# A change to a kernel

A Trainium2 kernel in Tile for eight cores. Each change is traced through the code before it is run; then its result is given, and at the end why.

## The inputs

From the reference program:

~~~python
kernel_name = 'mk_early_fusion_d1_tok_img512_r4_610bca'
~~~

The reference program's inputs, by name, type and shape, before any split over the cores:

~~~text
x: bfloat16 [64, 3, 96, 96]
txt: bfloat16 [64, 77, 128]
L0_tok_W_main: bfloat16 [64, 768]
L0_tok_b_main: bfloat16 [64]
L0_tok_W_sx: bfloat16 [16, 768]
L0_tok_b_sx: bfloat16 [16]
L0_tok_W_sy: bfloat16 [16, 768]
L0_tok_b_sy: bfloat16 [16]
L0_tok_ln_g: bfloat16 [128]
L0_tok_ln_b: bfloat16 [128]
L0_attn_Wq: bfloat16 [128, 512]
L0_attn_Wkv: bfloat16 [128, 1024]
L0_attn_Wo: bfloat16 [512, 128]
L0_attn_bo: bfloat16 [128]
L0_ffn_gate_w: bfloat16 [16, 128]
L0_ffn_expert_bias: bfloat16 [16]
L0_ffn_shared_gate_up: bfloat16 [256, 128]
L0_ffn_shared_down: bfloat16 [128, 128]
L0_ffn_expert_gate_up: bfloat16 [16, 256, 128]
L0_ffn_expert_down: bfloat16 [16, 128, 128]
~~~

## The kernel

This version passes the check below. Lines that stand in the diff are not repeated here, as marked.

~~~python
from concourse import mybir
import concourse.bass as bass
# ... lines 3 to 8 stand in the diff
S = 113
NI = 36
NT = 77
H4 = 4 * S
EPS = 1e-5
def input_shard_spec():
    return {"x": (CORES, None, None, None), "txt": (CORES, None, None)}
def kernel(tc, ins, outs):
# ... lines 17 to 59 stand in the diff
        nc.sync.dma_start_transpose(out=gwT[:], in_=ins["L0_ffn_gate_w"][:, :])
        nc.sync.dma_start_transpose(out=guT[:, :, 4096:4352], in_=ins["L0_ffn_shared_gate_up"][:, :])
# ... lines 62 to 302 stand in the diff
                inc = cc.remote_dma_broadcast_einops(every[hf][:], mine[hf][:], remote_sem=recv, repeat="R p f -> S p R f")
                cc.wait_inc(recv, inc, acquire=[every[hf][:]])
            nc.sync.dma_start(out=out.rearrange("(r g b) s d -> g r (b s) d", g=2, b=4)[hf].rearrange("r (p j) d -> p r (j d)", j=4),
                              in_=every[hf][:])
~~~

## The check

Each version is built for the chip and then run in the instruction-level simulator with its race detector on. The run must end, and the outputs must be finite and agree with the reference within bounds. A version can fail by a data race, a semaphore race, a deadlock, NaN or inf, wrong values, a read of memory that it has not written, or a refusal by the build. The simulator fills memory that was never written with NaN and refuses most reads of bytes that still belong to an earlier tile. Tile gives a tile its slot at its first write; tiles of one tag take their slots in the order in which the code first writes them, while other ready work may be reordered; a deadlock over slots is found when the kernel is built.

## Change 1, to the kernel above

~~~diff
--- before.py
+++ after.py
@@ -3,6 +3,7 @@
 ALU = mybir.AluOpType
 ACT = mybir.ActivationFunctionType
 BF = mybir.dt.bfloat16
+HF = mybir.dt.float16
 F32 = mybir.dt.float32
 AX = mybir.AxisListType
 CORES = ("core_a", "core_b", "hbm")
@@ -17,43 +18,47 @@
     nc = tc.nc
     V, A, P, T = nc.vector, nc.scalar, nc.gpsimd, nc.tensor
     out = outs[0]
-    with tc.sbuf_pool(name="cst", bufs=1) as cst, tc.sbuf_pool(name="wk", bufs=2) as wk:
-        A.preload_act_table_set("natural_log_exp_and_others")
+    with tc.sbuf_pool(name="cst", bufs=1) as cst, tc.sbuf_pool(name="wk", bufs=2) as wk, \
+            tc.psum_pool(name="ps", bufs=1) as ps:
+        mm = lambda shape, dt, name: ps.tile(shape, dt, name=name, tag="mm", bufs=2)
+        pair = lambda tag, name, rows=128: ps.tile([rows, 2, 512], F32, name=name, tag=tag)
         xs = cst.tile([96, 3, 8, 96], BF, name="xs")
-        for h in range(12):
-            eng = nc.sync if h % 2 == 0 else nc.scalar
-            eng.dma_start(out=xs[h * 8:(h + 1) * 8], in_=ins["x"][:, :, h * 8:(h + 1) * 8, :])
-        hT = cst.tile([128, 8, S], BF, name="hT")
-        txT = cst.tile([128, 1, 616], BF, name="txT")
-        txs = cst.tile([128, 1, 16], BF, name="txs")
-        txf = ins["txt"].rearrange("b s d -> (b s) d")
-        nc.sync.dma_start_transpose(out=txT[:, :, 0:608], in_=txf[0:608, :])
-        nc.sync.dma_start_transpose(out=txs[:], in_=txf[600:616, :])
+        xsrc = ins["x"].rearrange("b c (h p) w -> c h b (p w)", p=8)
+        xeng = [nc.sync, nc.scalar, nc.gpsimd]
+        txs = cst.tile([NT, 8, 128], BF, name="txs")
         wst = cst.tile([128, 48, 16], BF, name="wst")
-        P.memset(wst[:], 0.0)
+        V.memset(wst[64:96], 0.0)
+        P.dma_start(out=txs[:], in_=ins["txt"].rearrange("b s d -> s b d"))
+        for c in range(3):
+            dst = xs[:, c].rearrange("q p w -> q (p w)")
+            xeng[c].dma_start(out=dst, in_=xsrc[c])
         wsx = ins["L0_tok_W_sx"].rearrange("o (c x) -> o c x", x=16)
         wsy = ins["L0_tok_W_sy"].rearrange("o (c x) -> o c x", x=16)
-        nc.scalar.dma_start(out=wst[0:64], in_=ins["L0_tok_W_main"].rearrange("o (c x) -> o c x", x=16))
+        nc.sync.dma_start(out=wst[0:64], in_=ins["L0_tok_W_main"].rearrange("o (c x) -> o c x", x=16))
         nc.scalar.dma_start(out=wst[64:80, :, 8:16], in_=wsx[:, :, 0:8])
         nc.scalar.dma_start(out=wst[80:96, :, 0:8], in_=wsx[:, :, 8:16])
-        nc.scalar.dma_start(out=wst[96:112], in_=wsy[:, :, :])
-        nc.scalar.dma_start(out=wst[112:128], in_=wsy[:, :, :])
+        nc.sync.dma_start(out=wst[96:128], in_=wsy.unsqueeze(0).to_broadcast([2, 16, 48, 16]))
+        wq = cst.tile([128, 512], BF, name="wq")
+        wkv = cst.tile([128, 1024], BF, name="wkv")
+        wo = cst.tile([128, 4, 128], BF, name="wo")
+        nc.sync.dma_start(out=wkv[:], in_=ins["L0_attn_Wkv"][:, :])
+        nc.scalar.dma_start(out=wq[:], in_=ins["L0_attn_Wq"][:, :])
+        A.preload_act_table_set("natural_log_exp_and_others")
         vecb = cst.tile([128, 4], BF, name="vecb")
         col = lambda n: ins[n].rearrange("(o u) -> o u", u=1)
+        idf = cst.tile([128, 128], F32, name="idf")
+        P.memset(idf[:], 0.0)
+        P.affine_select(out=idf[:], in_=idf[:], compare_op=ALU.not_equal, fill=1.0, base=0,
+                        pattern=[[-1, 128]], channel_multiplier=1)
         P.dma_start(out=vecb[0:64, 0:1], in_=col("L0_tok_b_main"))
-        P.dma_start(out=vecb[64:80, 0:1], in_=col("L0_tok_b_sx"))
-        P.dma_start(out=vecb[80:96, 0:1], in_=col("L0_tok_b_sx"))
-        P.dma_start(out=vecb[96:112, 0:1], in_=col("L0_tok_b_sy"))
-        P.dma_start(out=vecb[112:128, 0:1], in_=col("L0_tok_b_sy"))
+        P.dma_start(out=vecb[64:96, 0:1], in_=col("L0_tok_b_sx").unsqueeze(0).to_broadcast([2, 16, 1]))
+        P.dma_start(out=vecb[96:128, 0:1], in_=col("L0_tok_b_sy").unsqueeze(0).to_broadcast([2, 16, 1]))
         P.dma_start(out=vecb[:, 1:2], in_=col("L0_tok_ln_g"))
         P.dma_start(out=vecb[:, 2:3], in_=col("L0_tok_ln_b"))
         P.dma_start(out=vecb[:, 3:4], in_=col("L0_attn_bo"))
-        wq = cst.tile([128, 512], BF, name="wq")
-        wkv = cst.tile([128, 1024], BF, name="wkv")
-        wo = cst.tile([128, 4, 128], BF, name="wo")
-        nc.sync.dma_start(out=wq[:], in_=ins["L0_attn_Wq"][:, :])
-        nc.sync.dma_start(out=wkv[:], in_=ins["L0_attn_Wkv"][:, :])
         nc.sync.dma_start(out=wo[:], in_=ins["L0_attn_Wo"].rearrange("(c p) d -> p c d", p=128))
+        ebias = cst.tile([S, 16], BF, name="ebias")
+        nc.sync.dma_start(out=ebias[:], in_=ins["L0_ffn_expert_bias"].rearrange("(u e) -> u e", u=1).to_broadcast([S, 16]))
         gwT = cst.tile([128, 1, 16], BF, name="gwT")
         guT = cst.tile([128, 1, 17 * 256], BF, name="guT")
         dnT = cst.tile([128, 1, 17 * 128], BF, name="dnT")
@@ -62,241 +67,331 @@
         nc.sync.dma_start_transpose(out=dnT[:, :, 2048:2176], in_=ins["L0_ffn_shared_down"][:, :])
         nc.sync.dma_start_transpose(out=guT[:, :, 0:4096], in_=ins["L0_ffn_expert_gate_up"].rearrange("e f d -> (e f) d"))
         nc.sync.dma_start_transpose(out=dnT[:, :, 0:2048], in_=ins["L0_ffn_expert_down"].rearrange("e f d -> (e f) d"))
-        ebias = cst.tile([S, 16], BF, name="ebias")
-        nc.sync.dma_start(out=ebias[:], in_=ins["L0_ffn_expert_bias"].rearrange("(u e) -> u e", u=1).to_broadcast([S, 16]))
-        idf = cst.tile([128, 128], F32, name="idf")
-        P.memset(idf[:], 0.0)
-        P.affine_select(out=idf[:], in_=idf[:], compare_op=ALU.not_equal, fill=1.0, base=0,
-                        pattern=[[-1, 128]], channel_multiplier=1)
-        idb = cst.tile([128, 128], BF, name="idb")
-        V.tensor_copy(idb[:], idf[:])
-        cm = cst.tile([128, 128], BF, name="cm")
-        V.tensor_scalar(cm[:], idf[:], -1.0 / 128, None, ALU.add)
-        om = cst.tile([128, 128], BF, name="om")
-        V.memset(om[:], 1.0 / 128)
-        ones = cst.tile([128, 128], BF, name="ones")
-        V.memset(ones[:], 1.0)
-        epsc = cst.tile([128, 1], F32, name="epsc")
-        V.memset(epsc[:], EPS)
-        vec = cst.tile([128, 4], F32, name="vec")
-        V.tensor_copy(vec[:], vecb[:])
-        vsb = cst.tile([S, 8, 8, 65], BF, name="vsb")
-        V.memset(vsb[:, :, :, 64:65], 1.0)
         selfW = cst.tile([128, 3, 2, 128], BF, name="selfW")
         nX = cst.tile([128, 3, 2, 64], BF, name="nX")
         nY = cst.tile([128, 3, 64], BF, name="nY")
         P.memset(selfW[:], 0.0)
         P.memset(nX[:], 0.0)
         P.memset(nY[:], 0.0)
-        hnT = cst.tile([128, 8, S], BF, name="hnT")
-        h2T = cst.tile([128, 8, S], BF, name="h2T")
-        xnT = cst.tile([128, 8, S], BF, name="xnT")
-        qT = cst.tile([128, 4, 8, S], BF, name="qT")
-        kT = cst.tile([128, 4, 8, S], BF, name="kT")
+        om = cst.tile([128, 128], BF, name="om")
+        V.memset(om[:], 1.0 / 128)
+        epsc = cst.tile([128, 1], F32, name="epsc")
+        V.memset(epsc[:], EPS)
+        idb = cst.tile([128, 128], BF, name="idb")
+        V.tensor_copy(idb[:], idf[:])
+        cm = cst.tile([128, 128], BF, name="cm")
+        V.tensor_scalar(cm[:], idf[:], -1.0 / 128, None, ALU.add)
+        vsb = cst.tile([S, 8, 8, 65], HF, name="vsb")
+        P.memset(vsb[:, :, :, 64:65], 1.0)
+        idh = cst.tile([128, 128], HF, name="idh")
+        P.tensor_copy(idh[:], idf[:])
+        sel = cst.tile([8, 8, S], BF, name="sel")
+        P.tensor_copy(sel[:], idf[0:8, 0:8].unsqueeze(2).to_broadcast([8, 8, S]))
+        hT = cst.tile([128, 8, S], HF, name="hT")
+        hnT = cst.tile([128, 8, S], HF, name="hnT")
+        h2T = cst.tile([128, 8, S], HF, name="h2T")
+        xnT = cst.tile([128, 8, S], HF, name="xnT")
+        qT = cst.tile([128, 4, 8, S], HF, name="qT")
+        kT = cst.tile([128, 4, 8, S], HF, name="kT")
         oT = cst.tile([128, 4, 8, S], BF, name="oT")
         XT = cst.tile([128, 3, 2, 288], BF, name="XT")
-        def ln_core(pool, src, n, dst, gcol=None, bcol=None, view=lambda t: t):
-            cen = pool.tile([128, 512], F32, name="cen", tag="mm", bufs=2)
-            T.matmul(cen[:, 0:n], cm[:], src, start=True, stop=True)
+        def ln_rs(cen, n, mk, bias=0.0):
             sq = wk.tile([128, 512], BF, name="sq", tag="sq")
-            A.activation(sq[:, 0:n], cen[:, 0:n], ACT.Square)
-            var = pool.tile([128, 512], F32, name="var", tag="mm", bufs=2)
+            A.activation(sq[:, 0:n], cen, ACT.Square, bias=bias)
+            var = mk("var")
             T.matmul(var[:, 0:n], om[:], sq[:, 0:n], start=True, stop=True)
             rs = wk.tile([128, 512], F32, name="rs", tag="rs")
             A.activation(rs[:, 0:n], var[:, 0:n], ACT.Ln, bias=epsc[:])
             A.activation(rs[:, 0:n], rs[:, 0:n], ACT.Exp, scale=-0.5)
-            if gcol is None:
-                V.tensor_tensor(dst, view(cen[:, 0:n]), view(rs[:, 0:n]), ALU.mult)
-            else:
-                t = wk.tile([128, 512], BF, name="lnt", tag="lnt")
-                V.scalar_tensor_tensor(t[:, 0:n], cen[:, 0:n], gcol, rs[:, 0:n], ALU.mult, ALU.mult)
-                V.tensor_scalar(dst, t[:, 0:n], bcol, None, ALU.add)
-        with tc.psum_pool(name="ps", bufs=1) as ps:
-            P.tensor_copy(txT[:, 0, 608:616], txs[:, 0, 8:16])
-            txv = txT[:, 0, :].rearrange("p (b s) -> p b s", b=8)
-            P.tensor_copy(hT[:, :, NI:S], txv)
-            for hf in range(2):
-                ln_core(ps, txT[:, 0, hf * 308:(hf + 1) * 308], 308, hnT[:, hf * 4:(hf + 1) * 4, NI:S],
-                        view=lambda t: t.rearrange("p (b s) -> p b s", b=4))
-            wt = ps.tile([128, 3, 2, 128], BF, name="wt", tag="mm", bufs=2)
-            for k in range(6):
-                T.transpose(wt[:, k // 2, k % 2, :], wst[:, k * 8:(k + 1) * 8, :].rearrange("p a b -> p (a b)"), idb[:])
-            V.tensor_copy(selfW[:, :, :, 0:96], wt[:, :, :, 0:96])
-            V.tensor_copy(selfW[:, :, 1, 96:112], wt[:, :, 0, 96:112])
-            V.tensor_copy(selfW[:, :, 0, 112:128], wt[:, :, 1, 112:128])
-            V.tensor_copy(nX[:, :, :, 0:16], wt[:, :, :, 80:96])
-            V.tensor_copy(nX[:, :, :, 48:64], wt[:, :, :, 64:80])
-            V.tensor_copy(nY[:, :, 0:16], wt[:, :, 1, 96:112])
-            V.tensor_copy(nY[:, :, 48:64], wt[:, :, 0, 112:128])
-            for c in range(3):
-                xp = ps.tile([128, 6, 12, 8], BF, name="xp", tag="sc", bufs=3)
-                xr = wk.tile([96, 6, 8, 16], BF, name="xr", tag="xr", bufs=3)
-                V.tensor_copy(xr[:].rearrange("p w y x -> p y w x"), xs[:, c].rearrange("p y (w x) -> p y w x", x=16))
-                for w in range(6):
-                    T.transpose(xp[:, w].rearrange("p a b -> p (a b)"), xr[:, w].rearrange("p y x -> p (y x)"), idb[0:96, 0:96])
-                dst = XT[:, c].rearrange("p s (w h b) -> p w h s b", w=6, h=6)
-                src = xp[:].rearrange("p w (h s) b -> p w h s b", s=2)
-                for s in range(2):
-                    o = dst[:, :, :, s, :]
-                    i = src[:, :, :, s, :]
-                    if s == 0:
-                        V.tensor_copy(o, i)
-                    else:
-                        A.activation(o, i, ACT.Copy)
-            tok = ps.tile([128, 512], F32, name="tok", tag="mm", bufs=2)
-            k = 0
-            for c in range(3):
-                for s in range(2):
-                    T.matmul(tok[:, 0:288], selfW[:, c, s, :], XT[:, c, s, :], start=(k == 0), stop=False, skip_group_check=True)
-                    k += 1
-            tv = tok[:, 0:288].rearrange("p (w h b) -> p w h b", w=6, h=6)
-            for c in range(3):
-                for s in range(2):
-                    T.matmul(tok[64:96, 0:240], nX[:, c, s, 0:32], XT[:, c, s, 48:288], start=False, stop=False, skip_group_check=True)
-                    T.matmul(tok[64:96, 48:288], nX[:, c, s, 32:64], XT[:, c, s, 0:240], start=False, stop=False, skip_group_check=True)
-                xv = XT[:, c].rearrange("p s (w h b) -> p s w h b", w=6, h=6)
-                T.matmul(tv[96:128, :, 0:5, :], nY[:, c, 0:32], xv[:, 0, :, 1:6, :], start=False, stop=False, skip_group_check=True)
-                T.matmul(tv[96:128, :, 1:6, :], nY[:, c, 32:64], xv[:, 1, :, 0:5, :], start=False, stop=(c == 2), skip_group_check=True)
-            tokb = wk.tile([128, 288], BF, name="tokb", bufs=1)
-            A.activation(tokb[:], tok[:, 0:288], ACT.Identity, bias=vec[:, 0:1])
-            hI = wk.tile([128, 288], BF, name="hI", bufs=1)
-            ln_core(ps, tokb[:], 288, hI[:], gcol=vec[:, 1:2], bcol=vec[:, 2:3])
-            perm = lambda t: t.rearrange("p (w h b) -> p b h w", w=6, h=6)
-            for b2 in range(8):
-                pass
-            P.tensor_copy(hT[:, :, 0:NI].rearrange("p b (h w) -> p w h b", h=6), hI[:].rearrange("p (w h b) -> p w h b", w=6, h=6))
-            cen = ps.tile([128, 512], F32, name="cen", tag="mm", bufs=2)
-            T.matmul(cen[:, 0:288], cm[:], hI[:], start=True, stop=True)
-            sq = wk.tile([128, 512], BF, name="sq", tag="sq")
-            A.activation(sq[:, 0:288], cen[:, 0:288], ACT.Square)
-            var = ps.tile([128, 512], F32, name="var", tag="mm", bufs=2)
-            T.matmul(var[:, 0:288], om[:], sq[:, 0:288], start=True, stop=True)
-            rs = wk.tile([128, 512], F32, name="rs", tag="rs")
-            A.activation(rs[:, 0:288], var[:, 0:288], ACT.Ln, bias=epsc[:])
-            A.activation(rs[:, 0:288], rs[:, 0:288], ACT.Exp, scale=-0.5)
+            return rs
+        mk_mm = lambda name: mm([128, 512], F32, name)
+        tp = mm([128, 8, 78], BF, "tp")
+        for b in range(8):
+            T.transpose(tp[:, b, 0:NT], txs[:, b, :], idb[0:NT, 0:NT])
+        V.tensor_copy(hT[:, :, NI:S], tp[:, :, 0:NT])
+        wt = mm([128, 3, 2, 128], BF, "wt")
+        for k in range(6):
+            T.transpose(wt[:, k // 2, k % 2, :], wst[:, k * 8:(k + 1) * 8, :].rearrange("p a b -> p (a b)"), idb[:])
+        A.activation(selfW[:, :, :, 0:96], wt[:, :, :, 0:96], ACT.Copy)
+        V.tensor_copy(selfW[:, :, 1, 96:112], wt[:, :, 0, 96:112])
+        V.tensor_copy(selfW[:, :, 0, 112:128], wt[:, :, 1, 112:128])
+        V.tensor_copy(nX[:, :, :, 0:16], wt[:, :, :, 80:96])
+        V.tensor_copy(nX[:, :, :, 48:64], wt[:, :, :, 64:80])
+        V.tensor_copy(nY[:, :, 0:16], wt[:, :, 1, 96:112])
+        V.tensor_copy(nY[:, :, 48:64], wt[:, :, 0, 112:128])
+        for c in range(3):
+            xr = wk.tile([96, 6, 8, 16], BF, name="xr", tag="xr", bufs=3)
+            V.tensor_copy(xr[:].rearrange("p w y x -> p y w x"), xs[:, c].rearrange("p y (w x) -> p y w x", x=16))
+            xp = ps.tile([128, 6, 12, 8], BF, name="xp", tag=("s1", "s2", "o")[c])
             for w in range(6):
-                V.tensor_tensor(hnT[:, :, 0:NI].rearrange("p b (h w) -> p w h b", h=6)[:, w],
-                                cen[:, w * 48:(w + 1) * 48].rearrange("p (h b) -> p h b", h=6),
-                                rs[:, w * 48:(w + 1) * 48].rearrange("p (h b) -> p h b", h=6), ALU.mult)
-            gdr = [nc.dram_tensor("gdr%d" % i, [16, H4], BF) for i in range(2)]
-            Gb = [cst.tile([128, 16, H4], BF, name="Gb%d" % i) for i in range(2)]
-            for hf in range(2):
-                bs = slice(hf * 4, hf * 4 + 4)
-                hn = hnT[:, bs, :].rearrange("p b s -> p (b s)")
-                for c in range(4):
-                    qp = ps.tile([128, 512], F32, name="qp", tag="mm", bufs=2)
-                    T.matmul(qp[:, 0:H4], wq[:, c * 128:(c + 1) * 128], hn, start=True, stop=True)
-                    A.activation(qT[:, c, bs, :].rearrange("p b s -> p (b s)"), qp[:, 0:H4], ACT.Copy, scale=0.125)
-                    kp = ps.tile([128, 512], F32, name="kp", tag="mm", bufs=2)
-                    T.matmul(kp[:, 0:H4], wkv[:, c * 128:(c + 1) * 128], hn, start=True, stop=True)
-                    V.tensor_copy(kT[:, c, bs, :].rearrange("p b s -> p (b s)"), kp[:, 0:H4])
-                for b in range(hf * 4, hf * 4 + 4):
-                    vp = ps.tile([S, 512], F32, name="vp", tag="mm", bufs=2)
-                    T.matmul(vp[:], hnT[:, b, :], wkv[:, 512:1024], start=True, stop=True)
-                    A.activation(vsb[:, b, :, 0:64], vp[:].rearrange("p (h d) -> p h d", h=8), ACT.Copy)
-                for b in range(hf * 4, hf * 4 + 4):
-                    s1 = ps.tile([S, 2, 512], F32, name="s1", tag="sc", bufs=3)
-                    for c in range(4):
-                        for p in range(2):
-                            r = slice(p * 64, p * 64 + 64)
-                            T.matmul(s1[:, p, c * S:(c + 1) * S], qT[r, c, b, :], kT[r, c, b, :], start=True, stop=True)
-                    nm = wk.tile([S, 2, 4], BF, name="nm", tag="nm")
-                    V.tensor_reduce(nm[:], s1[:, :, 0:H4].rearrange("p a (c k) -> p a c k", c=4), AX.X, ALU.max, negate=True)
-                    dg = wk.tile([S, 2, 4, S], BF, name="dg", tag="dg")
-                    P.tensor_tensor(dg[:].rearrange("p a c q -> p (a c) q"),
-                                    idb[0:S, 0:S].unsqueeze(1).to_broadcast([S, 8, S]),
-                                    nm[:].rearrange("p a c -> p (a c)").unsqueeze(2).to_broadcast([S, 8, S]), ALU.mult)
-                    s2 = ps.tile([S, 2, 512], F32, name="s2", tag="sc", bufs=3)
-                    for c in range(4):
-                        for p in range(2):
-                            r = slice(p * 64, p * 64 + 64)
-                            T.matmul(s2[:, p, c * S:(c + 1) * S], kT[r, c, b, :], qT[r, c, b, :], start=(c == 0), stop=False, skip_group_check=True)
-                    for p in range(2):
-                        T.matmul(s2[:, p, 0:H4], ones[0:S, 0:S], dg[:, p].rearrange("p c q -> p (c q)"), start=False, stop=True, skip_group_check=True)
-                    pt = wk.tile([S, 2, H4], BF, name="pt", tag="pt")
-                    A.activation(pt[:], s2[:, :, 0:H4], ACT.Exp)
-                    o = ps.tile([S, 2, 512], F32, name="o", tag="sc", bufs=3)
-                    for c in range(4):
-                        for p in range(2):
-                            T.matmul(o[:, p, c * 65:(c + 1) * 65], pt[:, p, c * S:(c + 1) * S], vsb[:, b, 2 * c + p, :], start=True, stop=True)
-                    ov = o[:, :, 0:260].rearrange("p a (c d) -> p a c d", c=4)
-                    rc = wk.tile([S, 2, 4], F32, name="rc", tag="rc")
-                    V.reciprocal(rc[:], ov[:, :, :, 64])
-                    on = wk.tile([S, 4, 2, 64], BF, name="on", tag="on")
-                    for p in range(2):
-                        V.tensor_tensor(on[:, :, p, :], ov[:, p, :, 0:64], rc[:, p, :].unsqueeze(2).to_broadcast([S, 4, 64]), ALU.mult)
-                    ot = ps.tile([128, 4, 114], BF, name="ot", tag="mm", bufs=2)
-                    for c in range(4):
-                        T.transpose(ot[:, c, 0:S], on[:, c].rearrange("p a d -> p (a d)"), idb[0:S, 0:S])
-                    A.activation(oT[:, :, b, :], ot[:, :, 0:S], ACT.Copy)
-                ap_ = ps.tile([128, 512], F32, name="ap_", tag="mm", bufs=2)
-                for c in range(4):
-                    T.matmul(ap_[:, 0:H4], wo[:, c, :], oT[:, c, bs, :].rearrange("p b s -> p (b s)"), start=(c == 0), stop=(c == 3))
-                h2 = h2T[:, bs, :].rearrange("p b s -> p (b s)")
-                V.scalar_tensor_tensor(h2, ap_[:, 0:H4], vec[:, 3:4], hT[:, bs, :].rearrange("p b s -> p (b s)"), ALU.add, ALU.add)
-                ln_core(ps, h2, H4, xnT[:, bs, :].rearrange("p b s -> p (b s)"))
-                lg = ps.tile([S, 4, 16], F32, name="lg", tag="mm", bufs=2)
-                for j in range(4):
-                    T.matmul(lg[:, j, :], xnT[:, hf * 4 + j, :], gwT[:, 0, :], start=True, stop=True)
-                ex = wk.tile([S, 4, 16], F32, name="ex")
-                A.activation(ex[:], lg[:], ACT.Exp, scale=-1.0)
-                V.tensor_scalar(ex[:], ex[:], 1.0, None, ALU.add)
-                af = wk.tile([S, 4, 16], F32, name="af")
-                V.reciprocal(af[:], ex[:])
-                rsc = wk.tile([S, 4, 16], F32, name="rsc")
-                V.tensor_tensor(rsc[:], af[:], ebias[:].unsqueeze(1).to_broadcast([S, 4, 16]), ALU.add)
-                m8 = wk.tile([S, 4, 8], F32, name="m8")
-                for j in range(4):
-                    V.max(m8[:, j, :], rsc[:, j, :])
-                gt = wk.tile([S, 4, 16], F32, name="gt")
-                V.tensor_tensor(gt[:], rsc[:], m8[:, :, 2:3].to_broadcast([S, 4, 16]), ALU.is_ge)
-                V.tensor_tensor(gt[:], gt[:], af[:], ALU.mult)
-                gs = wk.tile([S, 4], F32, name="gs")
-                V.tensor_reduce(gs[:], gt[:], AX.X, ALU.add)
-                V.tensor_scalar(gs[:], gs[:], 1e-9, None, ALU.add)
-                gr = wk.tile([S, 4], F32, name="gr")
-                V.reciprocal(gr[:], gs[:])
-                gb = wk.tile([S, 4, 16], BF, name="gb")
-                V.tensor_tensor(gb[:], gt[:], gr[:].unsqueeze(2).to_broadcast([S, 4, 16]), ALU.mult)
-                gtp = ps.tile([16, 4, 114], BF, name="gtp", tag="mm", bufs=2)
-                for j in range(4):
-                    T.transpose(gtp[:, j, 0:S], gb[:, j, :], idb[0:S, 0:S])
-                gts = wk.tile([16, H4], BF, name="gts")
-                V.tensor_copy(gts[:].rearrange("p (j s) -> p j s", j=4), gtp[:, :, 0:S])
-                nc.sync.dma_start(out=gdr[hf][:, :], in_=gts[:])
-                for q4 in range(4):
-                    nc.sync.dma_start(out=Gb[hf][:, q4 * 4:q4 * 4 + 4, :],
-                                      in_=gdr[hf][q4 * 4:q4 * 4 + 4, :].unsqueeze(0).to_broadcast([128, 4, H4]))
+                T.transpose(xp[:, w].rearrange("p a b -> p (a b)"), xr[:, w].rearrange("p y x -> p (y x)"), idb[0:96, 0:96])
+            dst = XT[:, c].rearrange("p s (b h w) -> p s w h b", w=6, h=6)
+            src = xp[:].rearrange("p w (h s) b -> p s w h b", s=2)
+            V.tensor_copy(dst[:, 0], src[:, 0])
+            A.activation(dst[:, 1], src[:, 1], ACT.Copy)
+        vec = cst.tile([128, 4], F32, name="vec")
+        P.tensor_copy(vec[:], vecb[:])
+        gcm = cst.tile([128, 128], HF, name="gcm")
+        P.tensor_scalar(gcm[:], cm[:], vec[:, 1:2], None, ALU.mult)
+        tok = mm([128, 512], F32, "tok")
+        k = 0
+        for c in range(3):
+            for s in range(2):
+                T.matmul(tok[:, 0:288], selfW[:, c, s, :], XT[:, c, s, :], start=(k == 0), stop=False, skip_group_check=True)
+                k += 1
+        tx = tok[:, 0:288].rearrange("p (r w) -> p r w", w=6)
+        ty = tok[:, 0:288].rearrange("p (b r) -> p b r", b=8)
+        for c in range(3):
+            xx = XT[:, c].rearrange("p s (r w) -> p s r w", w=6)
+            xy = XT[:, c].rearrange("p s (b r) -> p s b r", b=8)
+            T.matmul(tx[64:96, :, 0:5], nX[:, c, 0, 0:32], xx[:, 0, :, 1:6], start=False, stop=False, skip_group_check=True)
+            T.matmul(ty[96:128, :, 0:30], nY[:, c, 0:32], xy[:, 0, :, 6:36], start=False, stop=False, skip_group_check=True)
+            T.matmul(tx[64:96, :, 1:6], nX[:, c, 0, 32:64], xx[:, 0, :, 0:5], start=False, stop=False, skip_group_check=True)
+            T.matmul(ty[96:128, :, 6:36], nY[:, c, 32:64], xy[:, 1, :, 0:30], start=False, stop=False, skip_group_check=True)
+            T.matmul(tx[64:96, :, 0:5], nX[:, c, 1, 0:32], xx[:, 1, :, 1:6], start=False, stop=False, skip_group_check=True)
+            T.matmul(tx[64:96, :, 1:6], nX[:, c, 1, 32:64], xx[:, 1, :, 0:5], start=False, stop=(c == 2), skip_group_check=True)
+        cb = mm([128, 4], F32, "cb")
+        T.matmul(cb[:, 0:1], cm[:], vecb[:, 2:3], start=True, stop=True)
+        cbv = cst.tile([128, 1], F32, name="cbv")
+        V.tensor_copy(cbv[:], cb[:, 0:1])
+        tokb = wk.tile([128, 288], HF, name="tokb", bufs=1)
+        A.activation(tokb[:], tok[:, 0:288], ACT.Identity, bias=vec[:, 0:1])
+        cen = mk_mm("cen")
+        T.matmul(cen[:, 0:288], cm[:], tokb[:], start=True, stop=True)
+        rs = ln_rs(cen[:, 0:288], 288, mk_mm)
+        t1 = wk.tile([128, 288], HF, name="t1", bufs=1)
+        V.tensor_tensor(t1[:], cen[:, 0:288], rs[:, 0:288], ALU.mult)
+        P.tensor_scalar(hT[:, :, 0:NI], t1[:].rearrange("p (b r) -> p b r", b=8), vec[:, 1:2], vec[:, 2:3], ALU.mult, ALU.add)
+        cen = mk_mm("cen")
+        T.matmul(cen[:, 0:288], gcm[:], t1[:], start=True, stop=True)
+        rs = ln_rs(cen[:, 0:288], 288, mk_mm, bias=cbv[:])
+        V.scalar_tensor_tensor(hnT[:, :, 0:NI], cen[:, 0:288].rearrange("p (b r) -> p b r", b=8), cbv[:],
+                               rs[:, 0:288].rearrange("p (b r) -> p b r", b=8), ALU.add, ALU.mult)
+        for hf in range(2):
+            bs = slice(hf * 4, hf * 4 + 4)
+            cen = ps.tile([128, 512], F32, name="cent", tag=("s1", "s2")[hf])
+            T.matmul(cen[:, 0:308], cm[:], hT[:, bs, NI:S], start=True, stop=True)
+            rs = ln_rs(cen[:, 0:308], 308, lambda name: ps.tile([128, 512], F32, name=name, tag="o"))
+            V.tensor_tensor(hnT[:, bs, NI:S], cen[:, 0:308].rearrange("p (b s) -> p b s", b=4),
+                            rs[:, 0:308].rearrange("p (b s) -> p b s", b=4), ALU.mult)
+        tags = ("s1", "s2", "o")
+        n = 0
+        for c in range(4):
+            for w, dstT in ((wq, qT), (wkv, kT)):
+                pp = pair(tags[n % 3], "qk")
+                n += 1
+                for hf in range(2):
+                    T.matmul(pp[:, hf, 0:308], w[:, c * 128:(c + 1) * 128], hnT[:, hf * 4:hf * 4 + 4, NI:S], start=True, stop=True)
+                o = dstT[:, c, :, NI:S].rearrange("p (a b) s -> p a b s", a=2)
+                i = pp[:, :, 0:308].rearrange("p a (b s) -> p a b s", b=4)
+                if w is wq:
+                    A.activation(o, i, ACT.Copy, scale=0.125)
+                else:
+                    V.tensor_copy(o, i)
+        for c2 in range(2):
+            for w, dstT in ((wq, qT), (wkv, kT)):
+                pp = pair(tags[n % 3], "qk")
+                n += 1
+                for k in range(2):
+                    c = c2 * 2 + k
+                    T.matmul(pp[:, k, 0:288], w[:, c * 128:(c + 1) * 128], hnT[:, :, 0:NI], start=True, stop=True)
+                o = dstT[:, c2 * 2:c2 * 2 + 2, :, 0:NI]
+                i = pp[:, :, 0:288].rearrange("p a (b s) -> p a b s", b=8)
+                if w is wq:
+                    A.activation(o, i, ACT.Copy, scale=0.125)
+                else:
+                    V.tensor_copy(o, i)
+        gdr = [nc.dram_tensor("gdr%d" % i, [16, H4], BF) for i in range(2)]
+        Gb = [cst.tile([128, 16, H4], BF, name="Gb%d" % i) for i in range(2)]
+        st = {}
+        def do_v(b):
+            vp = mm([S, 512], F32, "vp")
+            T.matmul(vp[:], hnT[:, b, :], wkv[:, 512:1024], start=True, stop=True)
+            A.activation(vsb[:, b, :, 0:64], vp[:].rearrange("p (h d) -> p h d", h=8), ACT.Copy)
+        def do_s1(b):
+            s1 = pair("s1", "s1", S)
+            for c in range(4):
+                for p in range(2):
+                    r = slice(p * 64, p * 64 + 64)
+                    T.matmul(s1[:, p, c * S:(c + 1) * S], qT[r, c, b, :], kT[r, c, b, :], start=True, stop=True)
+            nm = wk.tile([S, 8], BF, name="nm", tag="nm")
+            st["nm", b] = nm
+            st["s1", b] = s1
+        def do_red(b):
+            V.tensor_reduce(st["nm", b][:].rearrange("q (a c) -> q a c", a=2),
+                            st["s1", b][:, :, 0:H4].rearrange("p a (c k) -> p a c k", c=4), AX.X, ALU.max, negate=True)
+        def do_nmt(b):
+            nmp = mm([8, 114], BF, "nmp")
+            T.transpose(nmp[:, 0:S], st["nm", b][:], idb[0:S, 0:S])
+            nms = wk.tile([8, S], BF, name="nms", tag="nms")
+            V.tensor_copy(nms[:], nmp[:, 0:S])
+            st["nms", b] = nms
+        def do_s2(b):
+            s2 = pair("s2", "s2", S)
+            for c in range(4):
+                for p in range(2):
+                    r = slice(p * 64, p * 64 + 64)
+                    T.matmul(s2[:, p, c * S:(c + 1) * S], kT[r, c, b, :], qT[r, c, b, :], start=(c == 0), stop=False, skip_group_check=True)
+            st["s2", b] = s2
+        def do_exp(b):
+            s2 = st["s2", b]
+            for c in range(4):
+                for p in range(2):
+                    T.matmul(s2[:, p, c * S:(c + 1) * S], sel[:, p * 4 + c, :], st["nms", b][:], start=False, stop=(c == 3), skip_group_check=True)
+            pt = wk.tile([S, 2, H4], HF, name="pt", tag="pt")
+            A.activation(pt[:], s2[:, :, 0:H4], ACT.Exp)
+            st["pt", b] = pt
+        def do_pv(b):
+            o = pair("o", "o", S)
+            pt = st["pt", b]
+            for c in range(4):
+                for p in range(2):
+                    T.matmul(o[:, p, c * 65:(c + 1) * 65], pt[:, p, c * S:(c + 1) * S], vsb[:, b, 2 * c + p, :], start=True, stop=True)
+            st["o", b] = o
+        def do_norm(b):
+            ov = st["o", b][:, :, 0:260].rearrange("p a (c d) -> p a c d", c=4)
+            rc = wk.tile([S, 2, 4], F32, name="rc", tag="rc")
+            V.reciprocal(rc[:], ov[:, :, :, 64])
+            on = wk.tile([S, 4, 2, 64], BF, name="on", tag="on")
+            V.tensor_tensor(on[:].rearrange("q c p d -> q p c d"), ov[:, :, :, 0:64],
+                            rc[:].unsqueeze(3).to_broadcast([S, 2, 4, 64]), ALU.mult)
+            st["on", b] = on
+        def do_ot(b):
+            ot = mm([128, 4, 114], BF, "ot")
+            for c in range(4):
+                T.transpose(ot[:, c, 0:S], st["on", b][:, c].rearrange("p a d -> p (a d)"), idb[0:S, 0:S])
+            A.activation(oT[:, :, b, :], ot[:, :, 0:S], ACT.Copy)
+        def chain(hf, mk):
+            bs = slice(hf * 4, hf * 4 + 4)
+            ap_ = mk("ap_")
+            for c in range(4):
+                T.matmul(ap_[:, 0:H4], wo[:, c, :], oT[:, c, bs, :].rearrange("p b s -> p (b s)"), start=(c == 0), stop=(c == 3))
+            h2 = h2T[:, bs, :].rearrange("p b s -> p (b s)")
+            V.scalar_tensor_tensor(h2, ap_[:, 0:H4], vec[:, 3:4], hT[:, bs, :].rearrange("p b s -> p (b s)"), ALU.add, ALU.add)
+            yield
+            cen = mk("cen")
+            T.matmul(cen[:, 0:H4], cm[:], h2, start=True, stop=True)
+            rs = ln_rs(cen[:, 0:H4], H4, mk)
+            V.tensor_tensor(xnT[:, bs, :].rearrange("p b s -> p (b s)"), cen[:, 0:H4], rs[:, 0:H4], ALU.mult)
+            yield
+            lg = mk("lg")
+            lv = lg[0:S, 0:64].rearrange("p (j e) -> p j e", j=4)
+            for j in range(4):
+                T.matmul(lv[:, j, :], xnT[:, hf * 4 + j, :], gwT[:, 0, :], start=True, stop=True)
+            ex = wk.tile([S, 4, 16], F32, name="ex")
+            A.activation(ex[:], lv, ACT.Exp, scale=-1.0)
+            yield
+            V.tensor_scalar(ex[:], ex[:], 1.0, None, ALU.add)
+            af = wk.tile([S, 4, 16], F32, name="af")
+            V.reciprocal(af[:], ex[:])
+            rsc = wk.tile([S, 4, 16], F32, name="rsc")
+            V.tensor_tensor(rsc[:], af[:], ebias[:].unsqueeze(1).to_broadcast([S, 4, 16]), ALU.add)
+            m8 = wk.tile([S, 4, 8], F32, name="m8")
+            for j in range(4):
+                V.max(m8[:, j, :], rsc[:, j, :])
+            gt = wk.tile([S, 4, 16], F32, name="gt")
+            V.tensor_tensor(gt[:], rsc[:], m8[:, :, 2:3].to_broadcast([S, 4, 16]), ALU.is_ge)
+            V.tensor_tensor(gt[:], gt[:], af[:], ALU.mult)
+            gs = wk.tile([S, 4], F32, name="gs")
+            V.tensor_reduce(gs[:], gt[:], AX.X, ALU.add)
+            V.tensor_scalar(gs[:], gs[:], 1e-9, None, ALU.add)
+            gr = wk.tile([S, 4], F32, name="gr")
+            V.reciprocal(gr[:], gs[:])
+            gb = wk.tile([S, 4, 16], BF, name="gb")
+            V.tensor_tensor(gb[:], gt[:], gr[:].unsqueeze(2).to_broadcast([S, 4, 16]), ALU.mult)
+            yield
+            gtp = ps.tile([16, 4, 114], BF, name="gtp", tag=mk.tag, bufs=mk.bufs)
+            for j in range(4):
+                T.transpose(gtp[:, j, 0:S], gb[:, j, :], idb[0:S, 0:S])
+            gts = wk.tile([16, H4], BF, name="gts")
+            V.tensor_copy(gts[:].rearrange("p (j s) -> p j s", j=4), gtp[:, :, 0:S])
+            nc.sync.dma_start(out=gdr[hf][:, :], in_=gts[:])
+            for q4 in range(4):
+                nc.sync.dma_start(out=Gb[hf][:, q4 * 4:q4 * 4 + 4, :],
+                                  in_=gdr[hf][q4 * 4:q4 * 4 + 4, :].unsqueeze(0).to_broadcast([128, 4, H4]))
+            yield
+        class Mk:
+            def __init__(self, tag, bufs):
+                self.tag, self.bufs = tag, bufs
+            def __call__(self, name):
+                return ps.tile([128, 512], F32, name=name, tag=self.tag, bufs=self.bufs)
+        chA = chain(0, Mk("mm", 2))
+        chB = chain(1, Mk("o", 1))
+        do_s1(0)
+        do_red(0)
+        do_v(0)
+        do_v(1)
+        for t in range(10):
+            if t < 8:
+                do_nmt(t)
+                if t + 1 < 8:
+                    do_s1(t + 1)
+                do_s2(t)
+                if t + 1 < 8:
+                    do_red(t + 1)
+                do_exp(t)
+            if 1 <= t <= 8:
+                do_pv(t - 1)
+                do_norm(t - 1)
+            if 2 <= t:
+                do_ot(t - 2)
+            if t + 2 < 8:
+                do_v(t + 2)
+            if t >= 5:
+                next(chA, None)
         every = [cst.tile([S, 8, 512], BF, name="every%d" % i) for i in range(2)]
         mine = [cst.tile([S, 512], BF, name="mine%d" % i) for i in range(2)]
-        with tc.psum_pool(name="pf", bufs=3) as pf:
-            for hf in range(2):
-                bs = slice(hf * 4, hf * 4 + 4)
-                xn = xnT[:, bs, :].rearrange("p b s -> p (b s)")
-                h2 = h2T[:, bs, :].rearrange("p b s -> p (b s)")
-                acc = pf.tile([S, 4, 128], F32, name="acc", bufs=2)
-                tokcols = lambda ap, j: ap.rearrange("p (t j) -> p j t", j=4)[:, j, :]
+        tokcols = lambda ap, j: ap.rearrange("p (t j) -> p j t", j=4)[:, j, :]
+        cnt = [0]
+        order = [16] + list(range(16))
+        def gate_up(hf, e, xu, tag):
+            xn = xnT[:, hf * 4:hf * 4 + 4, :].rearrange("p b s -> p (b s)")
+            gu = pair(tag, "gu")
+            T.matmul(gu[:, 0, 0:H4], guT[:, 0, e * 256:e * 256 + 128], xn, start=True, stop=True)
+            T.matmul(gu[:, 1, 0:H4], guT[:, 0, e * 256 + 128:e * 256 + 256], xu, start=True, stop=True)
+            sg = wk.tile([128, H4], BF, name="sg", tag="sg", bufs=4)
+            A.activation(sg[:], gu[:, 0, 0:H4], ACT.Silu)
+            hm = wk.tile([128, H4], BF, name="hm", tag="hm", bufs=4)
+            V.tensor_tensor(hm[:], gu[:, 1, 0:H4], sg[:], ALU.mult)
+            return hm
+        def down(acc, hm, e, last):
+            for j in range(4):
+                T.matmul(acc[:, j, :], tokcols(hm[:], j), dnT[:, 0, e * 128:(e + 1) * 128], start=False, stop=last, skip_group_check=True)
+        for _ in range(3):
+            next(chB)
+        xgp = {}
+        def mk_xg(hf, e):
+            xn = xnT[:, hf * 4:hf * 4 + 4, :].rearrange("p b s -> p (b s)")
+            eng = P if e % 2 else V
+            xg = wk.tile([128, H4], HF, name="xg", tag="xgp" if e % 2 else "xgv", bufs=16 if e % 2 else 4)
+            eng.tensor_tensor(xg[:], xn, Gb[hf][:, e, :], ALU.mult)
+            xgp[hf, e] = xg
+        seq = [(hf, e) for hf in range(2) for e in order]
+        accs = [None, None]
+        pend = []
+        for n, (hf, e) in enumerate(seq):
+            if e == 16:
+                accs[hf] = mm([S, 4, 128], F32, "acc")
+                h2 = h2T[:, hf * 4:hf * 4 + 4, :].rearrange("p b s -> p (b s)")
                 for j in range(4):
-                    T.matmul(acc[:, j, :], tokcols(h2, j), idb[:], start=(j == 0), stop=False, skip_group_check=True)
-                for n, e in enumerate([16] + list(range(16))):
-                    gp = pf.tile([128, 512], F32, name="gp")
-                    up = pf.tile([128, 512], F32, name="up")
-                    T.matmul(gp[:, 0:H4], guT[:, 0, e * 256:e * 256 + 128], xn, start=True, stop=True)
-                    if e < 16:
-                        xg = wk.tile([128, H4], BF, name="xg", tag="xg", bufs=4)
-                        eng = P if e % 2 else V
-                        eng.tensor_tensor(xg[:], xn, Gb[hf][:, e, :], ALU.mult)
-                        xu = xg[:]
-                    else:
-                        xu = xn
-                    T.matmul(up[:, 0:H4], guT[:, 0, e * 256 + 128:e * 256 + 256], xu, start=True, stop=True)
-                    sg = wk.tile([128, H4], BF, name="sg", tag="sg", bufs=4)
-                    A.activation(sg[:], gp[:, 0:H4], ACT.Silu)
-                    hm = wk.tile([128, H4], BF, name="hm", tag="hm", bufs=4)
-                    V.tensor_tensor(hm[:], up[:, 0:H4], sg[:], ALU.mult)
-                    for j in range(4):
-                        T.matmul(acc[:, j, :], tokcols(hm[:], j), dnT[:, 0, e * 128:(e + 1) * 128], start=False, stop=(n == 16), skip_group_check=True)
-                A.activation(mine[hf][:], acc[:].rearrange("p j d -> p (j d)"), ACT.Copy)
+                    T.matmul(accs[hf][:, j, :], tokcols(h2, j), idh[:], start=(j == 0), stop=False, skip_group_check=True)
+                xu = xnT[:, hf * 4:hf * 4 + 4, :].rearrange("p b s -> p (b s)")
+            else:
+                mk_xg(hf, e)
+                xu = xgp[hf, e][:]
+            tag = ("s1", "s2")[n % 2] if n < 6 else ("s1", "s2", "o")[n % 3]
+            hm = gate_up(hf, e, xu, tag)
+            pend.append((hf, e, hm))
+            if n in (1, 3):
+                next(chB, None)
+            if len(pend) > 2:
+                h_, e_, m_ = pend.pop(0)
+                down(accs[h_], m_, e_, e_ == order[-1])
+                if e_ == order[-1]:
+                    A.activation(mine[h_][:], accs[h_][:].rearrange("p j d -> p (j d)"), ACT.Copy)
+        for h_, e_, m_ in pend:
+            down(accs[h_], m_, e_, e_ == order[-1])
+        A.activation(mine[1][:], accs[1][:].rearrange("p j d -> p (j d)"), ACT.Copy)
         for hf in range(2):
             with tc.collective(replica_groups=[list(range(8))], shared_outs=[every[hf][:]], sems=1) as cc:
                 (recv,) = cc.sems
~~~

### Trace

1. Hunks in order.
   - Hunk 1 adds the name `HF` (float16).
   - Hunk 2 opens one PSUM pool `ps` (bufs=1) with helpers `mm` (tag "mm", bufs=2) and `pair` (tags "s1", "s2", "o", two banks). It reloads `xs`, `txs` and `wst` with other DMAs and moves the weight loads, `idf` and `ebias`.
   - Hunk 3 moves `hT`, `hnT`, `h2T`, `xnT`, `qT`, `kT` and `vsb` to HF and adds `idh`, `sel`, `gcm` and `cbv`. It turns `ln_core` into `ln_rs(cen, n, mk, bias)`, changes the column order of `XT` to (b h w), and pipelines attention over t=0..9.
   - It also writes the tail of each half as a generator `chain(hf, mk)`, run as `chA` on "mm" and `chB` on "o", and merges the two expert loops, with PSUM tags picked by n.

2. PSUM space. "mm" has two slots of one bank each: `[128, 512]` F32 is 2 KiB, and `tp` is 8*78*2 = 1248 B. "s1", "s2" and "o" have one slot each of `[rows, 2, 512]` F32, which is 4 KiB or two banks. The sum is 2 + 6 = 8 banks, which is what the Trainium skill gives per partition. It fits exactly, so no tag has a spare slot.

3. Is `wst` wholly written before its transposes? Rows 0:64 come from W_main, and rows 96:128 from the broadcast of `wsy` to 2x16. Rows 64:96 are zeroed by `V.memset(wst[64:96], 0.0)`, after which the halves 8:16 and 0:8 are filled. All 128 rows have a writer.

4. Transposes of 77 columns: `tp[:, b, 0:NT]` is bf16 with an odd count. The Trainium skill says a 2-byte transpose writes two slots as one word and pairs a last odd slot with zero. The pitch of 78 elements is 156 B, a multiple of 4, so each run starts on a word and the padding element takes the zero. `nmp[:, 0:S]` with pitch 114 behaves the same way.

5. Neighbour shifts of the token stage. With (b h w) order, r = b*6+h has 48 rows of six, so `tx[64:96, :, 0:5]` takes `xx[..., 1:6]`, the shift along w. `ty` has 36 per b, and 0:30 against 6:36 is one h row. The first `selfW` matmul starts the bank over all 128 rows, and the later ones have `start=False`. The folding of g into `gcm`, with `cbv` = cm·b as bias, gives cm·(g*t1+b), which is the second centring. These are consistent.

6. "mm" rotation before attention: `tok` holds one slot and `cb` the other. The next `cen` needs one of these two slots to come free, and the reader `tokb` of `tok` depends only on `tok` and `vec`. Then `cen` and `var` live together in the two "mm" slots, and `t1` reads `cen` after `rs`. Two live tiles meet two slots.

7. Text LayerNorm: `cen` takes tag "s1" or "s2", and `var` comes from the lambda with tag "o". `cen` stays live across `var`, but they sit under different tags, so each has its own slot.

8. Attention, first trip t=0: `do_nmt(0)` uses mm; `do_s1(1)` must have the slot of s1(0), whose reader `do_red(0)` was already traced. `do_s2(0)` opens the bank sums and `do_exp(0)` adds the `sel` products, then reads. Middle trip t=5: `do_pv(4)` takes "o" after `do_norm(3)` has read o(3). `do_ot(3)` completes `oT` for b=0..3, and `next(chA)` then reads exactly those. Last trip t=9: `do_ot(7)` completes `oT` for 4..7.

9. `chA` runs with `Mk("mm", 2)`. Trip t=5 does `ap_`, t=6 `cen` and `var`, t=7 `lg`, t=8 the gates and t=9 `gtp` and `Gb[0]`. At t=6 `cen` and `var` fill the two slots, and both are read by the end of that stage, so later "mm" tiles proceed. Five trips meet five yields.

10. `chB` runs with `Mk("o", 1)`, and is advanced by `for _ in range(3): next(chB)`. First trip: `ap_` takes the sole "o" slot after `do_norm(7)` frees it, and `h2` reads it, so it is free again. Second trip:
   `cen = mk("cen")`, `T.matmul(cen[:, 0:H4], cm[:], h2, ...)`, `rs = ln_rs(cen[:, 0:H4], H4, mk)`, `V.tensor_tensor(xnT[...], cen[:, 0:H4], rs[:, 0:H4], ALU.mult)`.
   Inside `ln_rs`, `var = mk("var")` asks the same `Mk`, so it is also tag "o" with bufs=1. The question is whether `cen` can be released before `var` is first written.

11. It cannot. The slot goes to `cen` at its matmul. `var` gets a slot at `T.matmul(var[:, 0:n], om[:], ...)`, which needs `cen` released. The release of `cen` waits for all its readers, the last being `V.tensor_tensor(xnT..., cen, rs)`. That reader needs `rs`, which the Ln makes from `var`. So var waits for cen, cen for the multiply, the multiply for rs, and rs for var. The cycle lies in data and slot count alone, so no reordering removes it.

12. Could the two-bank size of "o" hold both one-bank tiles? A tag has `bufs` slots sized to its largest tile, and one tile holds a slot, so the second bank of the slot is no second slot. Both the `pair` calls with "o" (pool bufs=1) and `Mk("o", 1)` give one slot. Steps 7 and 9 lack the cycle, the former by separate tags and the latter by bufs=2.

13. Remaining places. In the expert loop, n<6 keeps off "o" while `chB` advances at n=1 and n=3, and `Gb[1]` is written long before its first reader at n=18. `accs[0]` and `accs[1]` take the two "mm" slots with no other "mm" tile after them. `xg` has 16 and 4 slots. P's compute reads only SBUF in its new operations: `t1`, `idf`, `cm`, `vec`, `vecb`, `xn` and `Gb` are all SBUF tiles, in line with GpSimd having no PSUM access.

14. Mixed BF/HF matmul operands, such as `cm` with `tokb`, are a builder question; the Trainium skill does not say they are refused, and nothing printed shows a refusal. The possible faults are weaker than step 11, which holds on every schedule and shows up while the build hands out slots. The forecast is a deadlock over the single "o" slot between `cen` and `var` in `chain(1, Mk("o", 1))`.

Verdict before the run: it deadlocks (chance of passing: 4 in 100).

### Result

The version deadlocked.

~~~text
concourse.bass_interp.DeadlockException: Deadlock detected!
Tile var_873 (needed by I-874, InstMatmult from kernel.py::102) is waiting for a slot of tag 'o' of pool 'ps' (bufs=1); all of that tag's slots are held by cen_869.
Tile gu_1071 (needed by I-1072, InstMatmult from kernel.py::350) is waiting for a slot of tag 's1' of pool 'ps' (bufs=1); all of that tag's slots are held by gu_1032.
Tile gu_1084 (needed by I-1085, InstMatmult from kernel.py::350) is waiting for a slot of tag 's2' of pool 'ps' (bufs=1); all of that tag's slots are held by gu_1045.
If the tiles on a line above must be live at the same time, raise bufs= for their tag or give some of them another tag.
Core 0, ins I-876, InstActivation from kernel.py::104 deadlocked waiting for instruction I-874, InstMatmult from kernel.py::102 to complete in instruction I-876
Core 0, ins I-877, InstActivation from kernel.py::105 deadlocked waiting for instruction I-876, InstActivation from kernel.py::104 to complete in instruction I-877
Core 0, ins I-878, InstTensorTensor from kernel.py::275 deadlocked waiting for instruction I-877, InstActivation from kernel.py::105 to complete in instruction I-878
Core 0, ins I-880, InstMatmult from kernel.py::280 deadlocked waiting for instruction I-878, InstTensorTensor from kernel.py::275 to complete in instruction I-880
Core 0, ins I-880, InstMatmult from kernel.py::280 deadlocked waiting for instruction I-874, InstMatmult from kernel.py::102 to start in instruction I-880
Core 0, ins I-881, InstMatmult from kernel.py::280 deadlocked waiting for instruction I-878, InstTensorTensor from kernel.py::275 to complete in instruction I-881
Core 0, ins I-881, InstMatmult from kernel.py::280 deadlocked waiting for instruction I-874, InstMatmult from kernel.py::102 to start in instruction I-881
Core 0, ins I-881, InstMatmult from kernel.py::280 deadlocked waiting for instruction I-880, InstMatmult from kernel.py::280 to start in instruction I-881
[cut]
~~~

## Trying a fix

Step 11 found this fault: `var_873` waits at line 102 for the only slot of tag 'o', held by `cen_869`; I-876, I-877 and I-878 are its Ln, Exp and multiply. The repair can put `var` elsewhere; "mm" has two slots and serves both halves without more banks.

~~~diff
--- before.py
+++ after.py
@@ -272,5 +272,5 @@
             cen = mk("cen")
             T.matmul(cen[:, 0:H4], cm[:], h2, start=True, stop=True)
-            rs = ln_rs(cen[:, 0:H4], H4, mk)
+            rs = ln_rs(cen[:, 0:H4], H4, mk_mm)
             V.tensor_tensor(xnT[:, bs, :].rearrange("p b s -> p (b s)"), cen[:, 0:H4], rs[:, 0:H4], ALU.mult)
             yield
~~~

Half 0 keeps its tag, while half 1 holds `cen` on "o" and `var` on "mm", so the Ln, Exp and multiply can finish. PSUM stays at eight banks. The new `var` comes after the last `ot` and `gtp` of `chA` and before `accs[0]`; its reader ends without either accumulator, so no new cycle arises. The waits on "s1" and "s2" look secondary. The main risk is a numeric or race fault hidden so far. Chance of passing: 85 in 100.

The patched version passed the check.

The run confirms that moving `var` to "mm" cures the deadlock, and that no race or wrong value lay behind it in the check; the patched version was not run on a chip. The cycle is gone, not hidden. Half 1's `var` now takes its turn on "mm" after the last `ot` and `gtp`. The printed lines show no other place with the same slip.

## Why change 1 failed

The deciding rule, from the code and the message, is that two tiles of one tag that must be live together need two slots of that tag. Before the change `ln_core` took both `cen` and `var` on tag "mm" with `bufs=2`, in both halves. The change kept that for `chA` through `Mk("mm", 2)`, but gave `chB` a tag with one slot.

On a chip. The build stops while the instructions are being ordered, so no program exists and nothing reaches a chip.

The trace in hindsight. The forecast before the run of change 1 was right. Steps 10 and 11 decided it: they name the pair, the tag and the slot count that the message gives. Step 12 also holds: the second bank of "o" is no second slot.

Recounts agree: 2 + 6 banks, five yields, three plus two advances of `chB`, and the first reader of `Gb[1]` at n = 18. Step 13's statement that no "mm" tile follows the accumulators holds in the patched version too: half 1's `var` is first written before `accs[0]`, so the accumulators still get their two slots. Step 14's doubt about `cm` (BF) with `tokb` (HF) is settled for the build and simulator, since the patched version keeps that matmul and passed.

To carry over. When a helper gets its tiles through a passed-in allocator, count the tiles live at once, including those of nested calls such as `ln_rs`, against the `bufs` of the allocator's tag at every call site. A two-bank slot still holds only one tile.
